# A change to a kernel

A Trainium2 kernel in raw Bass. Each change is traced through the code before it is run; then its result is given, and at the end why.

## The inputs

The reference program's inputs, by name, type and shape:

~~~text
x: float32 [64, 128, 384]
adj: float32 [64, 128, 128]
L0_gnn_W_left: float32 [2, 384, 384]
L0_gnn_W_right: float32 [2, 384, 384]
L0_gnn_W_lin: float32 [2, 384, 384]
L0_gnn_b_lin: float32 [2, 384]
L0_gnn_ln_a: float32 [2, 384]
L0_gnn_ln_b: float32 [2, 384]
L1_gnn_Wl: float32 [2, 384, 384]
L1_gnn_bl: float32 [2, 384]
L1_gnn_Ws: float32 [2, 384, 384]
L1_gnn_bs: float32 [2, 384]
L1_gnn_Wr: float32 [2, 384, 384]
L1_gnn_br: float32 [2, 384]
L1_gnn_ln_w: float32 [2, 384]
L1_gnn_ln_b: float32 [2, 384]
L2_gnn_Wq: float32 [384, 384]
L2_gnn_Wk: float32 [384, 384]
L2_gnn_Wv: float32 [384, 384]
L2_gnn_bv: float32 [384]
L2_gnn_Wo: float32 [384, 384]
L2_gnn_bo: float32 [384]
L3_gnn_W_left: float32 [384, 384]
L3_gnn_b_left: float32 [384]
L3_gnn_W_self: float32 [384, 384]
L3_gnn_b_self: float32 [384]
L3_gnn_W_right: float32 [384, 384]
L3_gnn_b_right: float32 [384]
L3_gnn_gamma: float32 [384]
L3_gnn_beta: float32 [384]
~~~

## The kernel

This version passes the check below. Parts that the changes do not touch are left out, as marked.

~~~python
from contextlib import ExitStack
import concourse.bass as bass
from concourse import mybir
F32 = mybir.dt.float32
F32R = mybir.dt.float32r
ALU = mybir.AluOpType
ACT = mybir.ActivationFunctionType
AX_X = mybir.AxisListType.X
B, S, H = 64, 128, 384
P = 128
KC = H // P
GB = 2
NIT = B // (2 * GB)
HE = H + 2
BN = 6
# ... lines 16 to 22 left out
    def sb(self, name, shape, dt=F32):
        return self.ctx.enter_context(self.nc.sbuf_tensor(self.prefix + name, [P] + shape, dt))
    def ps(self, name, shape):
        return self.ctx.enter_context(self.nc.psum_tensor(self.prefix + name, [P] + shape, F32))
    def sem(self, name):
        self.sems.append(self.nc.alloc_semaphore(self.prefix + name))
        return self.sems[-1]
class Shared:
    SLOTS = 6
    def __init__(self, nc, ctx):
        sb = lambda name, shape: ctx.enter_context(nc.sbuf_tensor(name, [P] + shape, F32))
# ... lines 34 to 40 left out
        self.xin = [sb(f"xin{p}", [GB, H]) for p in range(2)]
        self.adjin = [sb(f"adjin{p}", [GB, S]) for p in range(2)]
        self.o = [sb(f"o{p}", [GB, H]) for p in range(2)]
        self.x_loaded = [nc.alloc_semaphore(f"x_loaded{p}") for p in range(2)]
        self.adj_loaded = [nc.alloc_semaphore(f"adj_loaded{p}") for p in range(2)]
        self.stored = [nc.alloc_semaphore(f"stored{p}") for p in range(2)]
# ... lines 47 to 73 left out
def first(it):
    return isinstance(it, int) and it == 0
# ... lines 76 to 87 left out
def split_product(pe, out, his, los, rhis, rlos, first=True, close=True, late=None):
# ... lines 89 to 99 left out
def after(eng, sem, count):
    if not isinstance(count, int) or count > 0:
        eng.wait_ge(sem, count)
def gat_phase(nc, x_in, adj, b_lin, ln_a, ln_b, ln_a_cols, ln_b_cols, shared, weights, next_weights, next_adj, x_out, adj_t_out):
# ... lines 104 to 106 left out
    with ExitStack() as ctx:
# ... lines 108 to 120 left out
        xin, adjin, o = shared.xin, shared.adjin, shared.o
        x_loaded, adj_loaded, stored = shared.x_loaded, shared.adj_loaded, shared.stored
        base = shared.enter()
        xres = [m.sb(f"xres{p}", [GB, H]) for p in range(2)]
        adj_t = [m.sb(f"adj_t{p}", [GB, S]) for p in range(2)]
        masks = [m.sb(f"masks{p}", [GB, 2, S]) for p in range(2)]
        h_f = m.sb("h_f", [KC, GB, S])
        h_hi = [m.sb(f"h_hi{p}", [KC, GB, S], F32R) for p in range(2)]
        h_lo = [m.sb(f"h_lo{p}", [KC, GB, S], F32R) for p in range(2)]
# ... lines 130 to 153 left out
        ystats = m.sb("ystats", [GB, BN])
        ymv = [m.sb(f"ymv{p}", [GB, 2]) for p in range(2)]
        yv = m.sb("yv", [GB])
        yr = [m.sb(f"yr{p}", [GB]) for p in range(2)]
# ... lines 158 to 161 left out
        c_loaded = m.sem("c_loaded")
# ... lines 163 to 167 left out
        xin_free = [m.sem(f"xin_free{p}") for p in range(2)]
        tp_ready = m.sem("tp_ready")
        f_ready = m.sem("f_ready")
        hh_ready = m.sem("hh_ready")
        h_ready = m.sem("h_ready")
# ... lines 173 to 181 left out
        a_ready = m.sem("a_ready")
# ... lines 183 to 199 left out
        yst_ready = m.sem("yst_ready")
        ymv_ready = m.sem("ymv_ready")
        yv_ready = m.sem("yv_ready")
        yr_ready = m.sem("yr_ready")
        o_ready = m.sem("o_ready")
# ... lines 205 to 211 left out
        def next_of(it, k):
            return (it, (k + 1) // 2, (k + 1) % 2) if k < n - 1 else (it + 1, 0, 0)
# ... lines 214 to 265 left out
        def _(pool):
            pool.wait_ge(c_loaded, 16 * 6)
            def open_visit(it, l, p, v):
                if l == 0:
                    pool.wait_ge(adjt_ready, 2 * it + p + 1)
                    pool.sem_inc(pool_gate, 1)
                    pool.affine_select(out=masks[p][:, :, 0, :], in_=adj_t[p][:], compare_op=ALU.is_ge, fill=0.0,
                                       base=0, pattern=[[0, GB], [-1, S]], channel_multiplier=1)
                    pool.affine_select(out=masks[p][:, :, 1, :], in_=adjin[p][:], compare_op=ALU.is_gt, fill=0.0,
                                       base=0, pattern=[[0, GB], [1, S]], channel_multiplier=-1).then_inc(mask_ready, 1)
# ... lines 276 to 291 left out
            def half(it, k, has_prev, has_next):
                v = n * it + k
                pi, pl, pp = prev_of(it, k)
                ni, nl, np_ = next_of(it, k)
# ... lines 296 to 314 left out
        def _(act):
# ... lines 316 to 319 left out
            def open_visit(it, l, p, v):
                act.wait_ge(tp_ready, v + 1)
                if l == 0:
                    act.wait_ge(adjt_stored[p], 16 * it + 16)
                    act.activation(adj_t[p][:], tp[:, :, H:512], ACT.Copy).then_inc(adjt_ready, 1)
                    for b in range(GB):
                        i = act.activation(h_f[:, :, b, :], tp[:, b, 0:H].rearrange("p (c s) -> p c s", c=KC), ACT.Copy)
                else:
                    for c in range(KC):
                        i = act.activation(h_f[:, c], tp[:, :, c * P:(c + 1) * P], ACT.Relu,
                                           bias=b_cols[:, c:c + 1], scale=a_cols[:, c:c + 1])
                i.then_inc(f_ready, 1)
# ... lines 332 to 342 left out
            def keep_x(it, p, v):
                act.wait_ge(x_loaded[p], base + 16 * it + 16)
                act.wait_ge(tp_ready, v + 1)
                after(act, y_ready, 2 * it + p - 1)
                act.activation(xres[p][:], xin[p][:], ACT.Copy).then_inc(xin_free[p], 1)
# ... lines 348 to 352 left out
            def half(it, k, has_prev, has_next):
                v = n * it + k
                pi, pl, pp = prev_of(it, k)
                ni, nl, np_ = next_of(it, k)
# ... lines 357 to 378 left out
        def _(dve):
# ... lines 380 to 429 left out
            def out_stats(it, p):
                g = 2 * it + p
                dve.wait_ge(y_ready, g + 1)
                for b in range(GB):
                    dve.bn_stats(ystats[:, b], y[p][:, b]).then_inc(yst_ready, 1)
            def out_variance(it, p):
                g = 2 * it + p
                dve.wait_ge(yst_ready, GB * (g + 1))
                dve.sem_inc(dve_gate, 1)
                for b in range(GB):
                    dve.bn_aggr(ymv[p][:, b], ystats[:, b]).then_inc(ymv_ready, 1)
                dve.wait_ge(ymv_ready, GB * (g + 1))
                dve.tensor_scalar(yv[:].unsqueeze(2), ymv[p][:, :, 1:2], 1e-5, None, ALU.add).then_inc(yv_ready, 1)
            def output(it, p):
                g = 2 * it + p
                dve.wait_ge(yr_ready, g + 1)
                dve.wait_ge(stored[p], base + 16 * it + 16)
                for b in range(GB):
                    i = dve.tensor_scalar(o[p][:, b], y[p][:, b], ymv[p][:, b, 0:1], yr[p][:, b:b + 1],
                                          ALU.subtract, ALU.mult)
                i.then_inc(o_ready, 1)
            def half(it, k, has_prev, has_next):
                v = n * it + k
                pi, pl, pp = prev_of(it, k)
                ni, nl, np_ = next_of(it, k)
# ... lines 455 to 519 left out
        def _(pe):
            def open_visit(it, l, p, v):
                after(pe, f_ready, v)
                if l == 0:
                    pe.wait_ge(x_loaded[p], base + 16 * it + 16)
                    pe.wait_ge(adj_loaded[p], base + 16 * it + 16)
                    src = xin[p]
                else:
                    pe.wait_ge(tn_ready, v - 1)
                    src = tn
                for b in range(GB):
                    for c in range(KC):
                        i = pe.transpose(tp[:, b, c * P:(c + 1) * P], src[:, b, c * P:(c + 1) * P], ident[:])
                    if l == 0:
                        i = pe.transpose(tp[:, b, H:512], adjin[p][:, b], ident[:])
                i.then_inc(tp_ready, 1)
# ... lines 536 to 577 left out
            def half(it, k, has_prev, has_next):
                v = n * it + k
                l, p = k // 2, k % 2
                ni, nl, np_ = next_of(it, k)
# ... lines 582 to 592 left out
def digcn_phase(nc, x_in, adj_t, b_up, b_self, b_low, ln_g, ln_b, ln_g_cols, ln_b_cols, shared, next_weights, next_adj, x_out):
# ... lines 594 to 597 left out
    with ExitStack() as ctx:
# ... lines 599 to 608 left out
        xin, adjin, o = shared.xin, shared.adjin, shared.o
        x_loaded, adj_loaded, stored = shared.x_loaded, shared.adj_loaded, shared.stored
        base = shared.enter()
        xres = [m.sb(f"xres{p}", [GB, H]) for p in range(2)]
        adj_d = [m.sb(f"adj_d{p}", [GB]) for p in range(2)]
        masks = [m.sb(f"masks{p}", [GB, 2, S]) for p in range(2)]
        h_f = m.sb("h_f", [KC, GB, S])
        h_hi = [m.sb(f"h_hi{p}", [KC, GB, S], F32R) for p in range(2)]
        h_lo = [m.sb(f"h_lo{p}", [KC, GB, S], F32R) for p in range(2)]
# ... lines 618 to 624 left out
        mx = m.sb("mx", [GB])
        nb = m.sb("nb", [GB])
# ... lines 627 to 648 left out
        ystats = m.sb("ystats", [GB, BN])
        ymv = m.sb("ymv", [GB, 2])
        yv = m.sb("yv", [GB])
        yr = [m.sb(f"yr{p}", [GB]) for p in range(2)]
        ynm = [m.sb(f"ynm{p}", [GB]) for p in range(2)]
# ... lines 654 to 657 left out
        c_loaded = m.sem("c_loaded")
# ... lines 659 to 663 left out
        xin_free = [m.sem(f"xin_free{p}") for p in range(2)]
        tp_ready = m.sem("tp_ready")
        f_ready = m.sem("f_ready")
        hh_ready = m.sem("hh_ready")
        h_ready = m.sem("h_ready")
# ... lines 669 to 675 left out
        mx_ready = m.sem("mx_ready")
        nb_ready = m.sem("nb_ready")
# ... lines 678 to 684 left out
        a_ready = m.sem("a_ready")
# ... lines 686 to 701 left out
        yst_ready = m.sem("yst_ready")
        ymv_ready = m.sem("ymv_ready")
        yv_ready = m.sem("yv_ready")
        yr_ready = m.sem("yr_ready")
        ynm_ready = m.sem("ynm_ready")
        o_ready = m.sem("o_ready")
# ... lines 708 to 715 left out
        def next_of(it, k):
            return (it, (k + 1) // 2, (k + 1) % 2) if k < n - 1 else (it + 1, 0, 0)
# ... lines 718 to 761 left out
        def _(pool):
            def open_visit(it, l, p, v):
                if l == 0:
                    pool.wait_ge(adj_loaded[p], base + 16 * it + 16)
                    after(pool, au_ready, v - 1)
                    pool.sem_inc(pool_gate, 1)
                    pool.affine_select(out=masks[p][:, :, 0, :], in_=adjin[p][:], compare_op=ALU.is_gt, fill=0.0,
                                       base=0, pattern=[[0, GB], [-1, S]], channel_multiplier=1)
                    pool.affine_select(out=masks[p][:, :, 1, :], in_=adjin[p][:], compare_op=ALU.is_gt, fill=0.0,
                                       base=0, pattern=[[0, GB], [1, S]], channel_multiplier=-1).then_inc(mask_ready, 1)
# ... lines 772 to 803 left out
            def half(it, k, has_prev, has_next):
                v = n * it + k
                pi, pl, pp = prev_of(it, k)
                ni, nl, np_ = next_of(it, k)
# ... lines 808 to 827 left out
        def _(act):
# ... lines 829 to 832 left out
            def open_visit(l, v):
                act.wait_ge(tp_ready, v + 1)
                if l == 0:
                    for b in range(GB):
                        i = act.activation(h_f[:, :, b, :], tp[:, b, 0:H].rearrange("p (c s) -> p c s", c=KC), ACT.Copy)
                else:
                    for c in range(KC):
                        i = act.activation(h_f[:, c], tp[:, :, c * P:(c + 1) * P], ACT.Relu,
                                           bias=b_cols[:, c:c + 1], scale=g_cols[:, c:c + 1])
                i.then_inc(f_ready, 1)
# ... lines 843 to 854 left out
            def take_self(b, p, v):
                act.wait_ge(pj_ready, JOBS * v + LO_JOBS + b + 1)
                act.activation(vself[:, b], pj[:, (LO_JOBS + b) % RING, 0:H], ACT.Copy,
                               scale=dself[p][:, b:b + 1]).then_inc(self_taken, 1)
            def exps(it, l, p, v):
# ... lines 860 to 862 left out
                if l:
                    act.wait_ge(nb_ready, ML * 2 * it + 2 * (l - 1) + p + 1)
                for b in range(GB):
                    act.activation(e_s[:, b], us[:, 0, b], ACT.Exp, scale=1.0 / TEMPER,
                                   bias=nb[:, b:b + 1] if l else 0.0,
                                   accum_out=esum[p][:, b:b + 1]).then_inc(e_ready, 1)
            def take_transposed(it, l, p):
                c = ML * 2 * it + 2 * (l - 1) + p
                act.wait_ge(et_ready, c + 1)
                act.activation(e_t[:], us[:, 1], ACT.Copy).then_inc(et_taken, 1)
            def take_attention(v):
                act.wait_ge(au_ready, v + 1)
                act.activation(a_hi[:], au[:], ACT.Copy).then_inc(ah_ready, 1)
# ... lines 876 to 881 left out
            def keep_x(it, p, v):
                act.wait_ge(tp_ready, v + 1)
                after(act, y_ready, 2 * it + p - 1)
                act.activation(xres[p][:], xin[p][:], ACT.Copy).then_inc(xin_free[p], 1)
            def output(it, p):
                act.wait_ge(ynm_ready, 2 * it + p + 1)
                act.wait_ge(stored[p], base + 16 * it + 16)
                for b in range(GB):
                    i = act.activation(o[p][:, b], y[p][:, b], ACT.Identity, scale=yr[p][:, b:b + 1], bias=ynm[p][:, b:b + 1])
                i.then_inc(o_ready, 1)
            def half(it, k, has_prev, has_next):
                v = n * it + k
                pi, pl, pp = prev_of(it, k)
                ni, nl, np_ = next_of(it, k)
# ... lines 896 to 937 left out
            act.wait_ge(c_loaded, 16 * CONSTS)
            halves(act, L, half, last)
        @block.vector
        def _(dve):
            dve.memset(v_hi[:, :, :, H:HE].bitcast(F32), 1.0).then_inc(dconst, 1)
            dve.memset(v_lo[:, :, :, H:HE].bitcast(F32), 0.0).then_inc(dconst, 1)
            def split_weights(l):
                for w in range(3 * l, 3 * l + 3):
                    dve.wait_ge(w_hi_done, w + 1)
                    dve.tensor_tensor(w_lo[:, w], raw[:, w], w_hi[:, w].bitcast(F32), ALU.subtract).then_inc(w_ready, 1)
# ... lines 948 to 953 left out
            def open_visit(p, v):
                dve.wait_ge(hh_ready, v + 1)
                dve.tensor_tensor(h_lo[p][:], h_f[:], h_hi[p][:].bitcast(F32), ALU.subtract).then_inc(h_ready, 1)
            def row_max(it, l, p, v):
                c = ML * 2 * it + 2 * (l - 1) + p
                dve.wait_ge(us_ready, v + 1)
                dve.tensor_reduce(mx[:], us[:, 0], AX_X, ALU.max).then_inc(mx_ready, 1)
                dve.wait_ge(mx_ready, c + 1)
                dve.tensor_scalar(nb[:], mx[:], -1.0 / TEMPER, None, ALU.mult).then_inc(nb_ready, 1)
            def diagonal(it, p, v):
# ... lines 964 to 969 left out
                dve.tensor_tensor(dself[p][:], diag[:], adj_d[p][:], ALU.mult).then_inc(d_ready, 1)
            def take_f32(j, l, v):
                dve.wait_ge(pj_ready, JOBS * v + j + 1)
                dve.tensor_tensor(v_f[:, j // 2, j % 2], pj[:, j % RING, 0:H], v_bias[:, 3 * l + j % 2],
                                  ALU.add).then_inc(f32_taken, 1)
            def take_lo(j, v):
                dve.wait_ge(hi_ready, LO_JOBS * v + j + 1)
                dve.tensor_tensor(v_lo[:, j // 2, j % 2, 0:H], v_f[:, j // 2, j % 2],
                                  v_hi[:, j // 2, j % 2, 0:H].bitcast(F32), ALU.subtract).then_inc(lo_ready, 1)
            def take_attention(v):
                dve.wait_ge(ah_ready, v + 1)
                dve.tensor_tensor(a_lo[:], au[:], a_hi[:].bitcast(F32), ALU.subtract).then_inc(a_ready, 1)
            def close_sums(p, v):
                dve.wait_ge(cx_ready, v + 1)
                dve.scalar_tensor_tensor(part[:].unsqueeze(2), esum[p][:].unsqueeze(2), 1e-10, cx[:, :, H:H + 1],
                                         ALU.mult, ALU.add).then_inc(part_ready, 1)
                after(dve, tn_ready, v)
                for b in range(GB):
                    dve.wait_ge(own_ready, GB * v + b + 1)
                    dve.tensor_tensor(cn[:, b], cx[:, b, 0:H], own[:, b], ALU.add).then_inc(cn_ready, 1)
                dve.wait_ge(part_ready, v + 1)
                dve.tensor_tensor(den[:], part[:], dself[p][:], ALU.add).then_inc(den_ready, 1)
                dve.wait_ge(den_ready, v + 1)
                dve.scalar_tensor_tensor(dd[:], den[:], 1e-12, den[:], ALU.mult, ALU.mult).then_inc(dd_ready, 1)
            def close_stats(v):
                for b in range(GB):
                    dve.wait_ge(cn_ready, GB * v + b + 1)
                    dve.bn_stats(stats[:, b], cn[:, b]).then_inc(st_ready, 1)
            def close_variance(v):
                dve.wait_ge(st_ready, GB * (v + 1))
                dve.sem_inc(dve_gate, 1)
                for b in range(GB):
                    dve.bn_aggr(mv[:, b], stats[:, b]).then_inc(mv_ready, 1)
                dve.wait_ge(mv_ready, GB * (v + 1))
                dve.wait_ge(dd_ready, v + 1)
                dve.tensor_tensor(vs[:].unsqueeze(2), mv[:, :, 1:2], dd[:].unsqueeze(2), ALU.add).then_inc(vs_ready, 1)
            def shift(v):
                dve.wait_ge(rr_ready, v + 1)
                dve.scalar_tensor_tensor(nm[:].unsqueeze(2), mv[:, :, 0:1], -1.0, rr[:].unsqueeze(2), ALU.mult,
                                         ALU.mult).then_inc(nm_ready, 1)
            def residual(it, p):
                g = 2 * it + p
                after(dve, o_ready, g - 1)
                dve.wait_ge(xin_free[p], it + 1)
                dve.wait_ge(t3_ready, g + 1)
                dve.scalar_tensor_tensor(y[p][:], t3[:], 0.0, xres[p][:], ALU.max, ALU.add).then_inc(y_ready, 1)
            def out_stats(it, p):
                dve.wait_ge(y_ready, 2 * it + p + 1)
                for b in range(GB):
                    dve.bn_stats(ystats[:, b], y[p][:, b]).then_inc(yst_ready, 1)
            def out_variance(it, p):
                g = 2 * it + p
                dve.wait_ge(yst_ready, GB * (g + 1))
                dve.sem_inc(dve_gate, 1)
                for b in range(GB):
                    dve.bn_aggr(ymv[:, b], ystats[:, b]).then_inc(ymv_ready, 1)
                dve.wait_ge(ymv_ready, GB * (g + 1))
                dve.tensor_scalar(yv[:].unsqueeze(2), ymv[:, :, 1:2], 1e-5, None, ALU.add).then_inc(yv_ready, 1)
            def out_shift(it, p):
                g = 2 * it + p
                dve.wait_ge(yr_ready, g + 1)
                dve.scalar_tensor_tensor(ynm[p][:].unsqueeze(2), ymv[:, :, 0:1], -1.0, yr[p][:].unsqueeze(2), ALU.mult,
                                         ALU.mult).then_inc(ynm_ready, 1)
            def half(it, k, has_prev, has_next):
                v = n * it + k
                l, p = k // 2, k % 2
                pi, pl, pp = prev_of(it, k)
                ni, nl, np_ = next_of(it, k)
# ... lines 1038 to 1071 left out
            def last():
# ... lines 1073 to 1082 left out
                dve.tensor_tensor(t2[:], tn[:], g_row[:].unsqueeze(1).broadcast_to([P, GB, H]), ALU.mult).then_inc(t2_ready, 1)
                dve.wait_ge(t2_ready, g + 1)
                dve.tensor_tensor(t3[:], t2[:], b_row[:].unsqueeze(1).broadcast_to([P, GB, H]), ALU.add).then_inc(t3_ready, 1)
                residual(NIT - 1, 1)
                out_stats(NIT - 1, 1)
                out_variance(NIT - 1, 1)
                out_shift(NIT - 1, 1)
            adjacency_diagonal(0, 0, 0)
            open_visit(0, 0)
            split_weights(0)
            dve.wait_ge(c_loaded, 16 * CONSTS)
            halves(dve, L, half, last)
        @block.tensor
        def _(pe):
            def open_visit(it, l, p, v):
                if l == 0:
                    pe.wait_ge(x_loaded[p], base + 16 * it + 16)
                    src = xin[p]
                else:
                    pe.wait_ge(tn_ready, v - 1)
                    src = tn
                for b in range(GB):
                    for c in range(KC):
                        i = pe.transpose(tp[:, b, c * P:(c + 1) * P], src[:, b, c * P:(c + 1) * P], ident[:])
                i.then_inc(tp_ready, 1)
            def scores(v):
                pe.wait_ge(f_ready, v + 1)
                after(pe, e_ready, GB * v)
                for b in range(GB):
                    for c in range(KC):
                        i = pe.matmul(us[:, 0, b], h_f[:, c, b], h_f[:, c, b], start=(c == 0), stop=(c == KC - 1))
                i.then_inc(us_ready, 1)
            def transpose_exps(it, l, p, v):
                pe.wait_ge(e_ready, GB * (v + 1))
                after(pe, et_taken, ML * 2 * it + 2 * (l - 1) + p)
# ... lines 1118 to 1120 left out
            def project(j, it, l, p, v):
                if j == 0:
                    pe.wait_ge(h_ready, v + 1)
                if j in (1, 2):
                    after(pe, self_taken, GB * (v - 1) + j)
                else:
                    after(pe, f32_taken, LO_JOBS * v + (j - RING + 1 if j else 0))
                b, s = (j // 2, j % 2) if j < LO_JOBS else (j - LO_JOBS, 2)
                if first(it):
                    pe.wait_ge(w_ready, 3 * l + s + 1)
                w = 3 * l + s
                split_product(
                    pe, pj[:, j % RING, 0:H], [h_hi[p][:, c, b] for c in range(KC)], [h_lo[p][:, c, b] for c in range(KC)],
                    [w_hi[:, w, c] for c in range(KC)], [w_lo[:, w, c] for c in range(KC)]).then_inc(pj_ready, 1)
            def attend(v):
                after(pe, cn_ready, GB * v)
                pe.wait_ge(a_ready, v + 1)
                if first(v):
# ... lines 1139 to 1144 left out
            def half(it, k, has_prev, has_next):
                v = n * it + k
                l, p = k // 2, k % 2
                ni, nl, np_ = next_of(it, k)
# ... lines 1149 to 1155 left out
                if has_next:
                    open_visit(ni, nl, np_, v + 1)
                for j in range(4, JOBS):
                    project(j, it, l, p, v)
                attend(v)
            open_visit(0, 0, 0, 0)
            halves(pe, L, half, lambda: None)
def mha_phase(nc, x_in, adj, b_v, b_o, shared, next_weights, next_adj, x_out):
    n = 2
    HEADS = 12
    D = H // HEADS
    R = P // D
    SCALE = float(H) ** -0.5
    HJ = HEADS // 3
    with ExitStack() as ctx:
        m = Memory(nc, ctx, "mh_")
        raw, ident, mhalf_c = shared.raw, shared.ident, shared.mhalf_c
        w_count = list(shared.loads)
        w_hi = m.sb("w_hi", [4, KC, H], F32R)
        w_lo = m.sb("w_lo", [4, KC, H], F32R)
        bv_row = m.sb("bv_row", [H])
        bo_row = m.sb("bo_row", [H])
        xin, adjin, o = shared.xin, shared.adjin, shared.o
# ... lines 1179 to 1208 stand in the diff
        c_loaded = m.sem("c_loaded")
        w_hi_done = m.sem("w_hi_done")
        w_ready = m.sem("w_ready")
# ... lines 1212 to 1218 stand in the diff
        qk_taken = m.sem("qk_taken")
        v_done = m.sem("v_done")
# ... lines 1221 to 1232 stand in the diff
        p_ready = m.sem("p_ready")
        et_done = m.sem("et_done")
        et_taken = m.sem("et_taken")
        av_done = m.sem("av_done")
        oh_ready = m.sem("oh_ready")
        av_taken = m.sem("av_taken")
        wo_done = m.sem("wo_done")
        wo_taken = m.sem("wo_taken")
        yst_ready = m.sem("yst_ready")
# ... lines 1242 to 1247 stand in the diff
            return ra[:, (job + k) % 2, :]
        def e_bank(i):
            return rb[:, (i if i < 3 else i + 1) % 2, :]
        def v_bank():
            return rb[:, 1, :]
        def prev_of(it, k):
            return (it, 0) if k else (it - 1, 1)
        def next_of(it, k):
            return (it, 1) if k == 0 else (it + 1, 0)
        @block.sync
        def _(sp):
            def load_x(it, p, x=x_in, at=None):
                after(sp, xin_free[p], it)
                at = (2 * it + p) * GB if at is None else at
                sp.dma_start(xin[p][:], x[bass.ds(at, GB)].rearrange("b s h -> s b h")).then_inc(x_loaded[p], 16)
            def load_adj(it, p, a=adj, at=None):
                after(sp, a_ready, GB * R * (2 * it + p - 1))
                at = (2 * it + p) * GB if at is None else at
                sp.dma_start(adjin[p][:], a[bass.ds(at, GB)].rearrange("b s t -> s b t")).then_inc(adj_loaded[p], 16)
            def store(it, p):
                sp.wait_ge(o_ready, 2 * it + p + 1)
                g = (2 * it + p) * GB
                sp.dma_start(x_out[bass.ds(g, GB)].rearrange("b s h -> s b h"), o[p][:]).then_inc(stored[p], 16)
            sp.dma_start(bv_row[:], b_v.partition_broadcast(P)).then_inc(c_loaded, 16)
            sp.dma_start(bo_row[:], b_o.partition_broadcast(P)).then_inc(c_loaded, 16)
# ... lines 1273 to 1275 left out
            sp.wait_ge(w_ready, 4)
            shared.load(sp, next_weights)
            with sp.Fori(1, NIT - 1) as it:
                for p in range(2):
                    load_x(it + 1, p)
                    store(it - 1, p)
                    load_adj(it + 1, p)
            for p in range(2):
                sp.wait_ge(stored[p], base + 32)
                load_x(NIT, p, x_out, GB * p)
                store(NIT - 2, p)
                load_adj(NIT, p, next_adj, GB * p)
            for p in range(2):
                store(NIT - 1, p)
        @block.gpsimd
        def _(pool):
            def normalise(b, v):
                pool.wait_ge(rd_ready, GB * v + b + 1)
                for i in range(3):
# ... lines 1295 to 1317 stand in the diff
            def split_weights(*slots):
                for w in slots:
                    act.wait_ge(shared.loaded[w], 16 * w_count[w])
# ... lines 1321 to 1329 stand in the diff
                               ACT.Copy).then_inc(qk_taken, 1)
            def take_e(b, parts, v):
                for i in parts:
                    act.wait_ge(et_done, 3 * (GB * v + b) + i + 1)
                    act.activation(at[:, HJ * i:HJ * (i + 1)], e_bank(3 * b + i).rearrange("p (h s) -> p h s", h=HJ),
                                   ACT.Copy).then_inc(et_taken, 1)
            def take_o(b, k, v):
                act.wait_ge(av_done, GB * v + b + 1)
                act.activation(o_hi[:], a_bank(3 + 3 * b, k)[:, 0:H].rearrange("p (c s) -> p c s", c=KC),
                               ACT.Copy).then_inc(oh_ready, 1)
            def exps(part, b, v):
                if part == 0:
                    act.wait_ge(nb_ready, GB * v + b + 1)
# ... lines 1343 to 1356 stand in the diff
                    exps(2, 1, v - 1)
                    take_o(0, k, v - 1)
                    take_e(1, (0, 1, 2), v - 1)
                if has_next:
                    open_visit(0, v + 1, k)
                exps(0, 0, v)
                if has_prev:
                    take_o(1, k, v - 1)
                if has_next:
                    open_visit(1, v + 1, k)
                exps(1, 0, v)
                exps(2, 0, v)
            def last():
                v = n * NIT - 1
                exps(0, 1, v)
# ... lines 1372 to 1396 stand in the diff
            def scale_scores(it, b, p, v):
                dve.wait_ge(adj_loaded[p], base + 16 * it + 16)
                dve.wait_ge(sc_ready, GB * v + b + 1)
                for r in range(R):
                    dve.scalar_tensor_tensor(a_s[b][:, KC * r:KC * (r + 1)], sc[:, r, 0:KC * S].rearrange("p (c s) -> p c s", c=KC),
                                             SCALE, adjin[p][:, b].unsqueeze(1).broadcast_to([P, KC, S]),
# ... lines 1403 to 1427 stand in the diff
                                  o_hi[:].bitcast(F32), ALU.subtract).then_inc(av_taken, 1)
            def add_x(it, b, p, k, v):
# ... lines 1430 to 1477 stand in the diff
                    add_x(pi, 1, pp, k, v - 1)
# ... lines 1479 to 1508 stand in the diff
            def open_visit(it, b, p, v, k):
                if b == 0:
                    pe.wait_ge(x_loaded[p], base + 16 * it + 16)
# ... lines 1512 to 1518 stand in the diff
            def project_qk(c, k, v):
                if first(v):
                    pe.wait_ge(w_ready, 2)
                if c == 0:
                    pe.wait_ge(h_ready, GB * (v + 1))
                elif c == 1:
                    after(pe, wo_taken, GB * (v - 1))
                else:
                    pe.wait_ge(qk_taken, KC * v + 1)
                for w in range(2):
                    i = split_product(
                        pe, a_bank(c, k)[:, w * GB * S:(w + 1) * GB * S],
                        [w_hi[:, w, i, c * P:(c + 1) * P] for i in range(KC)],
                        [w_lo[:, w, i, c * P:(c + 1) * P] for i in range(KC)],
                        [h_hi[:, i].rearrange("p b s -> p (b s)") for i in range(KC)],
                        [h_lo[:, i].rearrange("p b s -> p (b s)") for i in range(KC)])
                i.then_inc(qk_done, 1)
            def project_v(b, v, has_prev):
                if has_prev:
                    pe.wait_ge(et_taken, 6 * (v - 1) + 3 * b + 2)
                else:
                    after(pe, v_taken, GB * v + b)
                if first(v):
                    pe.wait_ge(w_ready, 3)
                split_product(pe, v_bank()[:, 0:H], [h_hi[:, c, b] for c in range(KC)], [h_lo[:, c, b] for c in range(KC)],
                              [w_hi[:, 2, c] for c in range(KC)], [w_lo[:, 2, c] for c in range(KC)]).then_inc(v_done, 1)
            def scores(b, v):
                pe.wait_ge(qk_taken, KC * (v + 1))
                after(pe, a_ready, R * (GB * v + b))
                for c in range(KC):
                    for r in range(R):
# ... lines 1550 to 1552 left out
            def transpose_attention(b, parts, v, projects):
                for i in parts:
                    pe.wait_ge(p_ready, 3 * (GB * v + b) + i + 1)
                    if (b, i) == (0, 0):
                        after(pe, et_taken, 6 * v)
# ... lines 1558 to 1563 left out
                    for h in range(HJ):
                        t = pe.transpose(e_bank(3 * b + i)[:, h * S:(h + 1) * S], a_s[b][:, HJ * i + h], ident[:])
                    t.then_inc(et_done, 1)
            def attend(b, p, k, v, projects):
                pe.wait_ge(et_taken, 6 * v + 3 * b + 3)
                if b == 0:
                    if projects:
                        pe.wait_ge(qk_taken, KC * (v + 1) + 2)
                    else:
                        after(pe, wo_taken, GB * v)
                        after(pe, av_taken, GB * v)
                else:
                    pe.wait_ge(wo_taken, GB * v + 1)
                out = a_bank(3 + 3 * b, k)
                for c in range(KC):
                    for r in range(R):
                        h = R * c + r
# ... lines 1581 to 1583 left out
            def project_out(b, k, v, projects):
                pe.wait_ge(av_taken, GB * v + b + 1)
                if first(v):
# ... lines 1587 to 1589 left out
                split_product(pe, a_bank(4 + 4 * b, k)[:, 0:H], [o_hi[:, c] for c in range(KC)], [o_lo[:, c] for c in range(KC)],
                              [w_hi[:, 3, c] for c in range(KC)], [w_lo[:, 3, c] for c in range(KC)]).then_inc(wo_done, 1)
            def half(it, k, has_prev, has_next):
                v = n * it + k
                pi, pp = prev_of(it, k)
                ni, np_ = next_of(it, k)
# ... lines 1596 to 1603 left out
                if has_prev:
                    attend(0, pp, k, v - 1, True)
# ... lines 1606 to 1609 left out
                if has_next:
                    open_visit(ni, 0, np_, v + 1, k)
# ... lines 1612 to 1614 left out
                if has_prev:
                    attend(1, pp, k, v - 1, True)
# ... lines 1617 to 1675 left out
~~~

## The check

Each version is built for the chip and then run in the instruction-level simulator with its race detector on. The run must end, and the outputs must be finite and agree with the reference within bounds. A version can fail by a data race, a semaphore race, a deadlock, NaN or inf, wrong values, a read of memory that it has not written, or a refusal by the build. The simulator fills memory that was never written with NaN and refuses most reads of bytes that still belong to an earlier tile.

## Change 1, to the kernel above

~~~diff
--- before.py
+++ after.py
@@ -1179,30 +1179,28 @@
         x_loaded, adj_loaded, stored = shared.x_loaded, shared.adj_loaded, shared.stored
         base = shared.enter()
         xres = [m.sb(f"xres{p}", [GB, H]) for p in range(2)]
-        h_f = m.sb("h_f", [KC, GB, S])
         h_hi = m.sb("h_hi", [KC, GB, S], F32R)
         h_lo = m.sb("h_lo", [KC, GB, S], F32R)
         qk = m.sb("qk", [KC, 2, GB, S])
         v_s = [m.sb(f"v_s{p}", [GB, H]) for p in range(2)]
         a_s = [m.sb(f"a_s{b}", [HEADS, S]) for b in range(GB)]
         e_s = [m.sb(f"e_s{b}", [HEADS, S]) for b in range(GB)]
-        mx = [m.sb(f"mx{b}", [HEADS]) for b in range(GB)]
+        nb = [m.sb(f"nb{b}", [HEADS]) for b in range(GB)]
+        a_half = [m.sb(f"a_half{b}", [HEADS, S // 2]) for b in range(GB)]
         mn = [m.sb(f"mn{b}", [HEADS]) for b in range(GB)]
-        nb = [m.sb(f"nb{b}", [HEADS]) for b in range(GB)]
-        zero = [m.sb(f"zero{b}", [HEADS]) for b in range(GB)]
-        pad = [m.sb(f"pad{b}", [HEADS]) for b in range(GB)]
-        keep = [m.sb(f"keep{b}", [HEADS]) for b in range(GB)]
+        low = [m.sb(f"low{b}", [HEADS]) for b in range(GB)]
         esum = [m.sb(f"esum{b}", [HEADS]) for b in range(GB)]
         rec = m.sb("rec", [HEADS])
         rd = [m.sb(f"rd{b}", [HEADS]) for b in range(GB)]
         at = m.sb("at", [HEADS, S])
         o_hi = m.sb("o_hi", [KC, S], F32R)
         o_lo = m.sb("o_lo", [KC, S], F32R)
-        y = m.sb("y", [GB, H])
+        y = [m.sb(f"y{k}", [GB, H]) for k in range(n)]
         ystats = m.sb("ystats", [GB, BN])
-        ymv = m.sb("ymv", [GB, 2])
+        ymv = [m.sb(f"ymv{k}", [GB, 2]) for k in range(n)]
         yv = m.sb("yv", [GB])
         yr = m.sb("yr", [GB])
+        ynm = m.sb("ynm", [GB])
         ra = m.ps("ra", [2, 512])
         rb = m.ps("rb", [2, 512])
         sc = m.ps("sc", [R, 512])
@@ -1212,7 +1210,6 @@
         dve_gate = m.sem("dve_gate")
         xin_free = [m.sem(f"xin_free{p}") for p in range(2)]
         tp_ready = m.sem("tp_ready")
-        f_ready = m.sem("f_ready")
         hh_ready = m.sem("hh_ready")
         h_ready = m.sem("h_ready")
         qk_done = m.sem("qk_done")
@@ -1221,12 +1218,10 @@
         v_taken = m.sem("v_taken")
         sc_ready = m.sem("sc_ready")
         a_ready = m.sem("a_ready")
-        mx_ready = m.sem("mx_ready")
         nb_ready = m.sem("nb_ready")
+        half_ready = m.sem("half_ready")
         mn_ready = m.sem("mn_ready")
-        zero_ready = m.sem("zero_ready")
-        pad_ready = m.sem("pad_ready")
-        keep_ready = m.sem("keep_ready")
+        low_ready = m.sem("low_ready")
         e_ready = m.sem("e_ready")
         rec_ready = m.sem("rec_ready")
         rd_ready = m.sem("rd_ready")
@@ -1242,6 +1237,7 @@
         ymv_ready = m.sem("ymv_ready")
         yv_ready = m.sem("yv_ready")
         yr_ready = m.sem("yr_ready")
+        ynm_ready = m.sem("ynm_ready")
         o_ready = m.sem("o_ready")
         block = ctx.enter_context(nc.Block())
         def a_bank(job, k):
@@ -1295,23 +1291,42 @@
                     heads = slice(HJ * i, HJ * (i + 1))
                     pool.tensor_tensor(a_s[b][:, heads], e_s[b][:, heads],
                                        rd[b][:, heads].unsqueeze(2).broadcast_to([P, HJ, S]), ALU.mult).then_inc(p_ready, 1)
+            def halve(b, v):
+                pool.wait_ge(a_ready, R * (GB * v + b + 1))
+                pool.tensor_tensor(a_half[b][:], a_s[b][:, :, 0:S // 2], a_s[b][:, :, S // 2:S],
+                                   ALU.min).then_inc(half_ready, 1)
+            def keep_x(it, p, v):
+                pool.wait_ge(x_loaded[p], base + 16 * it + 16)
+                pool.wait_ge(tp_ready, GB * (v + 1))
+                after(pool, wo_taken, GB * (v - 1))
+                pool.tensor_tensor(xres[p][:], xin[p][:], bo_row[:].unsqueeze(1).broadcast_to([P, GB, H]),
+                                   ALU.add).then_inc(xin_free[p], 1)
             def out_norm(v):
                 pool.wait_ge(yv_ready, v + 1)
+                after(pool, ynm_ready, v)
                 pool.tensor_tensor(yr[:], yv[:], mhalf_c[:], ALU.pow).then_inc(yr_ready, 1)
             def half(it, k, has_prev, has_next):
                 v = n * it + k
+                ni, np_ = next_of(it, k)
                 if has_prev:
                     normalise(0, v - 1)
                 if not first(it):
                     out_norm(v - 2)
                 if has_prev:
+                    halve(1, v - 1)
                     normalise(1, v - 1)
+                halve(0, v)
+                if has_next:
+                    keep_x(ni, np_, v + 1)
             def last():
                 v = n * NIT - 1
                 normalise(0, v)
                 out_norm(v - 1)
+                halve(1, v)
                 normalise(1, v)
                 out_norm(v)
+            pool.wait_ge(c_loaded, 16 * 2)
+            keep_x(0, 0, 0)
             halves(pool, 1, half, last)
         @block.scalar
         def _(act):
@@ -1321,9 +1336,9 @@
                     act.activation(w_hi[:, w], raw[:, w], ACT.Copy).then_inc(w_hi_done, 1)
             def open_visit(b, v, k):
                 act.wait_ge(tp_ready, GB * v + b + 1)
-                after(act, h_ready, GB * (v - 1) + b + 1)
-                act.activation(h_f[:, :, b, :], a_bank(5 + 2 * b, k)[:, 0:H].rearrange("p (c s) -> p c s", c=KC),
-                               ACT.Copy).then_inc(f_ready, 1)
+                after(act, v_done, GB * v)
+                act.activation(h_hi[:, :, b, :], a_bank(5 + 2 * b, k)[:, 0:H].rearrange("p (c s) -> p c s", c=KC),
+                               ACT.Copy).then_inc(hh_ready, 1)
             def take_qk(c, k, v):
                 act.wait_ge(qk_done, KC * v + c + 1)
                 act.activation(qk[:, c], a_bank(c, k).rearrange("p (w b s) -> p w b s", w=2, b=GB),
@@ -1343,14 +1358,28 @@
                 for h in range(HJ * part, HJ * (part + 1)):
                     act.activation(e_s[b][:, h], a_s[b][:, h], ACT.Exp, bias=nb[b][:, h:h + 1],
                                    accum_out=esum[b][:, h:h + 1]).then_inc(e_ready, 1)
+            def out_variance(k, v):
+                act.wait_ge(ymv_ready, GB * (v + 1))
+                after(act, yr_ready, v)
+                act.activation(yv[:].unsqueeze(2), ymv[k][:, :, 1:2], ACT.Copy, bias=1e-5).then_inc(yv_ready, 1)
+            def output(it, p):
+                act.wait_ge(ynm_ready, 2 * it + p + 1)
+                act.wait_ge(stored[p], base + 16 * it + 16)
+                for b in range(GB):
+                    i = act.activation(o[p][:, b], y[p][:, b], ACT.Identity, scale=yr[:, b:b + 1], bias=ynm[:, b:b + 1])
+                i.then_inc(o_ready, 1)
             def half(it, k, has_prev, has_next):
                 v = n * it + k
+                if not first(it):
+                    out_variance(k, v - 2)
                 take_qk(0, k, v)
                 take_qk(1, k, v)
                 if has_prev:
                     take_e(0, (0, 1), v - 1)
                     exps(0, 1, v - 1)
                 take_qk(2, k, v)
+                if not first(it):
+                    output(it - 1, k)
                 if has_prev:
                     take_e(0, (2,), v - 1)
                     exps(1, 1, v - 1)
@@ -1372,25 +1401,23 @@
                 take_e(0, (0, 1, 2), v)
                 exps(1, 1, v)
                 exps(2, 1, v)
+                out_variance(0, v - 1)
                 take_o(0, 0, v)
                 take_e(1, (0, 1, 2), v)
+                output(NIT - 1, 0)
                 take_o(1, 0, v)
+                out_variance(1, v)
+                output(NIT - 1, 1)
             for b in range(GB):
                 open_visit(b, 0, -1)
             split_weights(0, 1, 2, 3)
             halves(act, 1, half, last)
         @block.vector
         def _(dve):
-            def open_visit(b, v):
-                dve.wait_ge(f_ready, GB * v + b + 1)
-                dve.tensor_copy(h_hi[:, :, b], h_f[:, :, b]).then_inc(hh_ready, 1)
+            def open_visit(b, v, k):
                 dve.wait_ge(hh_ready, GB * v + b + 1)
-                dve.tensor_tensor(h_lo[:, :, b], h_f[:, :, b], h_hi[:, :, b].bitcast(F32), ALU.subtract).then_inc(h_ready, 1)
-            def keep_x(it, p, v):
-                dve.wait_ge(x_loaded[p], base + 16 * it + 16)
-                dve.wait_ge(tp_ready, GB * (v + 1))
-                dve.tensor_tensor(xres[p][:], xin[p][:], bo_row[:].unsqueeze(1).broadcast_to([P, GB, H]),
-                                  ALU.add).then_inc(xin_free[p], 1)
+                dve.tensor_tensor(h_lo[:, :, b], a_bank(5 + 2 * b, k)[:, 0:H].rearrange("p (c s) -> p c s", c=KC),
+                                  h_hi[:, :, b].bitcast(F32), ALU.subtract).then_inc(h_ready, 1)
             def take_v(b, p, v):
                 dve.wait_ge(v_done, GB * v + b + 1)
                 dve.tensor_tensor(v_s[p][:, b], v_bank()[:, 0:H], bv_row[:], ALU.add).then_inc(v_taken, 1)
@@ -1403,25 +1430,21 @@
                                              ALU.mult, ALU.add).then_inc(a_ready, 1)
             def find_max(b, v):
                 dve.wait_ge(a_ready, R * (GB * v + b + 1))
-                dve.tensor_reduce(mx[b][:], a_s[b][:], AX_X, ALU.max).then_inc(mx_ready, 1)
-                dve.wait_ge(mx_ready, GB * v + b + 1)
-                dve.tensor_scalar(nb[b][:], mx[b][:], -1.0, None, ALU.mult).then_inc(nb_ready, 1)
+                dve.tensor_reduce(nb[b][:], a_s[b][:], AX_X, ALU.max, negate=True).then_inc(nb_ready, 1)
             def find_pads(b, v):
                 u = GB * v + b
-                dve.tensor_reduce(mn[b][:], a_s[b][:], AX_X, ALU.min).then_inc(mn_ready, 1)
+                dve.wait_ge(half_ready, u + 1)
+                dve.tensor_reduce(mn[b][:], a_half[b][:], AX_X, ALU.min).then_inc(mn_ready, 1)
                 dve.wait_ge(mn_ready, u + 1)
-                dve.tensor_scalar(zero[b][:], mn[b][:], 0.0, None, ALU.is_equal).then_inc(zero_ready, 1)
-                dve.wait_ge(zero_ready, u + 1)
-                dve.scalar_tensor_tensor(pad[b][:], mx[b][:], 0.0, zero[b][:], ALU.is_equal, ALU.mult).then_inc(pad_ready, 1)
-                dve.wait_ge(pad_ready, u + 1)
-                dve.tensor_scalar(keep[b][:], pad[b][:], -1.0, 1.0, ALU.mult, ALU.add).then_inc(keep_ready, 1)
+                dve.wait_ge(nb_ready, u + 1)
+                dve.tensor_tensor(low[b][:], nb[b][:], mn[b][:], ALU.min).then_inc(low_ready, 1)
             def sums(b, v):
                 u = GB * v + b
                 dve.wait_ge(e_ready, HEADS * (u + 1))
                 dve.reciprocal(rec[:], esum[b][:]).then_inc(rec_ready, 1)
                 dve.wait_ge(rec_ready, u + 1)
-                dve.wait_ge(keep_ready, u + 1)
-                dve.tensor_tensor(rd[b][:], rec[:], keep[b][:], ALU.mult).then_inc(rd_ready, 1)
+                dve.wait_ge(low_ready, u + 1)
+                dve.scalar_tensor_tensor(rd[b][:], low[b][:], 0.0, rec[:], ALU.is_lt, ALU.mult).then_inc(rd_ready, 1)
             def take_o(b, k, v):
                 dve.wait_ge(oh_ready, GB * v + b + 1)
                 dve.tensor_tensor(o_lo[:], a_bank(3 + 3 * b, k)[:, 0:H].rearrange("p (c s) -> p c s", c=KC),
@@ -1430,48 +1453,46 @@
                 u = GB * v + b
                 dve.wait_ge(wo_done, u + 1)
                 dve.wait_ge(xin_free[p], it + 1)
-                dve.tensor_tensor(y[:, b], a_bank(4 + 4 * b, k)[:, 0:H], xres[p][:, b], ALU.add).then_inc(wo_taken, 1)
-            def out_stats(b, v):
+                after(dve, o_ready, 2 * it + p - 1)
+                dve.tensor_tensor(y[p][:, b], a_bank(4 + 4 * b, k)[:, 0:H], xres[p][:, b], ALU.add).then_inc(wo_taken, 1)
+            def out_stats(b, p, v):
                 u = GB * v + b
                 dve.wait_ge(wo_taken, u + 1)
-                dve.bn_stats(ystats[:, b], y[:, b]).then_inc(yst_ready, 1)
+                dve.bn_stats(ystats[:, b], y[p][:, b]).then_inc(yst_ready, 1)
                 dve.wait_ge(yst_ready, u + 1)
                 dve.sem_inc(dve_gate, 1)
-                dve.bn_aggr(ymv[:, b], ystats[:, b]).then_inc(ymv_ready, 1)
-            def variance(v):
-                dve.wait_ge(ymv_ready, GB * (v + 1))
-                dve.tensor_scalar(yv[:].unsqueeze(2), ymv[:, :, 1:2], 1e-5, None, ALU.add).then_inc(yv_ready, 1)
-            def output(it, p):
+                dve.bn_aggr(ymv[p][:, b], ystats[:, b]).then_inc(ymv_ready, 1)
+            def out_shift(it, p):
                 g = 2 * it + p
                 dve.wait_ge(yr_ready, g + 1)
-                dve.wait_ge(stored[p], base + 16 * it + 16)
-                for b in range(GB):
-                    i = dve.tensor_scalar(o[p][:, b], y[:, b], ymv[:, b, 0:1], yr[:, b:b + 1], ALU.subtract, ALU.mult)
-                i.then_inc(o_ready, 1)
+                after(dve, o_ready, g)
+                dve.scalar_tensor_tensor(ynm[:].unsqueeze(2), ymv[p][:, :, 0:1], -1.0, yr[:].unsqueeze(2), ALU.mult,
+                                         ALU.mult).then_inc(ynm_ready, 1)
             def half(it, k, has_prev, has_next):
                 v = n * it + k
                 pi, pp = prev_of(it, k)
                 ni, np_ = next_of(it, k)
                 if has_prev:
                     find_pads(1, v - 1)
+                take_v(0, k, v)
+                if has_prev:
+                    sums(1, v - 1)
                 if not first(it):
-                    output(it - 1, k)
-                take_v(0, k, v)
-                if has_prev:
-                    sums(1, v - 1)
+                    out_shift(it - 1, k)
+                if has_prev:
                     take_o(0, k, v - 1)
                 scale_scores(it, 0, k, v)
                 find_max(0, v)
                 if has_prev:
                     add_x(pi, 0, pp, k, v - 1)
-                    out_stats(0, v - 1)
+                    out_stats(0, pp, v - 1)
                 take_v(1, k, v)
                 if has_next:
-                    open_visit(0, v + 1)
+                    open_visit(0, v + 1, k)
                 if has_prev:
                     take_o(1, k, v - 1)
                 if has_next:
-                    open_visit(1, v + 1)
+                    open_visit(1, v + 1, k)
                 find_pads(0, v)
                 sums(0, v)
                 if has_prev:
@@ -1479,30 +1500,25 @@
                 scale_scores(it, 1, k, v)
                 find_max(1, v)
                 if has_prev:
-                    out_stats(1, v - 1)
-                    variance(v - 1)
-                if has_next:
-                    keep_x(ni, np_, v + 1)
+                    out_stats(1, pp, v - 1)
             def last():
                 v = n * NIT - 1
                 find_pads(1, v)
-                output(NIT - 1, 0)
                 sums(1, v)
+                out_shift(NIT - 1, 0)
                 take_o(0, 0, v)
                 add_x(NIT - 1, 0, 1, 0, v)
-                out_stats(0, v)
+                out_stats(0, 1, v)
                 take_o(1, 0, v)
                 add_x(NIT - 1, 1, 1, 0, v)
-                out_stats(1, v)
-                variance(v)
-                output(NIT - 1, 1)
+                out_stats(1, 1, v)
+                out_shift(NIT - 1, 1)
             for b in range(GB):
-                open_visit(b, 0)
+                open_visit(b, 0, -1)
             for w in range(4):
                 dve.wait_ge(w_hi_done, w + 1)
                 dve.tensor_tensor(w_lo[:, w], raw[:, w], w_hi[:, w].bitcast(F32), ALU.subtract).then_inc(w_ready, 1)
             dve.wait_ge(c_loaded, 16 * 2)
-            keep_x(0, 0, 0)
             halves(dve, 1, half, last)
         @block.tensor
         def _(pe):
@@ -1512,7 +1528,7 @@
                     after(pe, qk_taken, KC * v)
                     after(pe, av_taken, GB * (v - 2) + 1)
                 else:
-                    pe.wait_ge(f_ready, GB * v + 1)
+                    pe.wait_ge(h_ready, GB * v + 1)
                 for c in range(KC):
                     i = pe.transpose(a_bank(5 + 2 * b, k)[:, c * P:(c + 1) * P], xin[p][:, b, c * P:(c + 1) * P], ident[:])
                 i.then_inc(tp_ready, 1)
~~~

### Trace

1. The diff, in order.
   - Buffers: `h_f`, `mx`, `zero`, `pad`, `keep` go; `a_half`, `low`, `ynm` come; `y` and `ymv` become pairs.
   - Semaphores: `f_ready`, `mx_ready`, `zero_ready`, `pad_ready`, `keep_ready` go; `half_ready`, `low_ready`, `ynm_ready` come.
   - Pool: gains `halve` and `keep_x`; `out_norm` gains a wait on `ynm_ready`.
   - Scalar: `open_visit` writes `h_hi` from PSUM after a `v_done` wait; gains `out_variance` and `output`.
   - Vector: `h_lo` comes from PSUM; `find_max` uses `negate=True`; `find_pads` and `sums` use `low`; `add_x` and `out_stats` are indexed by p; `out_shift` replaces `variance` and `output`; `half` and `last` are reordered.
   - Tensor: `open_visit` with b=1 waits `h_ready`, not `f_ready`.

2. Does the keep flag still mean the same? `low = min(nb, mn)` with nb = -max. It is below 0 when max > 0 or min < 0, so it is 0 only when max and min are both 0. That is the old pad case, and `is_lt` gives the old keep value. `a_half` has the minimum of the two 64-wide halves, so its row minimum equals that of `a_s`. Values agree.

3. Is `a_s` or `a_half` overwritten too early? `halve(b, v)` waits `a_ready >= R*(2v+b+1)`. `normalise(b, v)` writes `a_s` after `rd_ready`, which lies behind `low_ready`, `mn_ready` and `half_ready` on Vector. The next `scale_scores(b, v+1)` follows `find_pads(b, v)`, which waited `half_ready` and `mn_ready`. Both overwrites are ordered.

4. Are the new direct PSUM reads safe? `a_bank(5, k)` and `a_bank(7, k)` have the same parity, hence one bank. Scalar reads it, increments `hh_ready`, and Vector reads it only after `dve.wait_ge(hh_ready, ...)`, so these two reads do not collide. The Trainium skill page on PSUM makes even read against read on one bank and quadrant an error. Tensor's b=1 transpose waits `h_ready >= 2v+1`, behind both reads. The next `project_qk(0)` waits `h_ready >= 2(v+1)`, behind both b=1 reads. No conflict here.

5. Is `h_hi` overwritten while Tensor reads it? For visit v+1 Scalar waits `v_done >= 2(v+1)`, the second `project_v` of visit v, and `h_lo` follows through `hh_ready`. The place of `project_v` in Tensor's `half` is left out, so its progress against `open_visit` is not decided by printed lines.

6. Does `keep_x` keep `xres` and `xin` ordered? For v=2 it waits `wo_taken >= 2`, both additions of visit 0, the last readers of `xres[0]`. It waits `tp_ready >= 6`, all transposes of visit 2, before freeing `xin[0]`. `bo_row` is covered by `c_loaded >= 32`. Pool touches SBUF only. Ordered.

7. The output chain's counts. `out_variance(k, v)` waits `ymv_ready >= 2(v+1)` and `yr_ready >= v`, so `yv` is safe. `out_norm(v)` waits `yv_ready >= v+1` and `ynm_ready >= v`. `add_x` for group g waits `o_ready >= g-1`, behind output g-2, which used the same `y[p]`. `out_shift` for g waits `o_ready >= g`, protecting `ynm`. These counts match the data they guard.

8. Does the queue placement let those waits be met? Scalar's new `half` for visit v runs: `out_variance(k, v-2)`, `take_qk(0)`, `take_qk(1)`, `take_e(0, (0, 1), v-1)`, `exps(0, 1, v-1)`, `take_qk(2)`, `output(it-1, k)`, then `take_e(0, (2,), v-1)`, `exps(1, 1, v-1)`, `exps(2, 1, v-1)`. The signature is `exps(part, b, v)`, and the loop covers `range(HJ*part, HJ*(part+1))` with HJ = 12//3 = 4. So only heads 0 to 3 of batch 1 are issued before `output`; heads 4 to 11 come after it.

9. What does Vector issue? Its order is `find_pads(1, v-1)`, `take_v(0, k, v)`, `sums(1, v-1)`, `out_shift(it-1, k)`. `sums` begins with `dve.wait_ge(e_ready, HEADS * (u + 1))`, u = 2(v-1)+1, so it needs 24v.

10. First trips. With v=0 and v=1, `first(it)` is true and neither `output` nor `out_shift` is called. `sums(1, 0)` at v=1 waits 24. Scalar has 12 from batch 0, then 4, 4, 4 from batch 1, with no output between them. This trip passes that point.

11. Trip v=2 (it=1, k=0).
   - `e_ready` starts with 24 for visit 0 and 12 for batch 0 of visit 1, that is 36. `exps(0, 1, 1)` brings it to 40.
   - Scalar then reaches `output(0, 0)`, whose first wait is `ynm_ready >= 2*0+0+1 = 1`.
   - The only increment of `ynm_ready` is in `out_shift`. No earlier half called it, so the count is 0.
   - Vector's `out_shift(0, 0)` is behind `sums(1, 1)`, which waits `e_ready >= 12*4 = 48`.
   - The missing 8 increments are `exps(1, 1, 1)` and `exps(2, 1, 1)`, behind Scalar's blocked `output`.

12. Can something else supply either count? `e_ready` is incremented only by Scalar's exponentials, one per head, and `ynm_ready` only by Vector. The queues execute their waits in program order, and the Trainium skill's GPSIMD/TensorE pages name Scalar and Vector as strict FIFO. Pool's `out_norm(0)` can raise `yr_ready` to 1, but Vector never reaches the instruction that uses it. The cycle closes: output, `ynm_ready`, `out_shift`, `sums`, `e_ready`, later `exps`, output.

13. Middle and last trips. At v=10 the numbers would be `ynm_ready` 8 against a needed 9, and `e_ready` 232 against 240: the same cycle. In `last()`, all three `exps(., 1, v)` precede `output(NIT-1, 0)`, so that part has no such cycle.

14. Weighing. The old Vector-side output ran before `sums` and depended on no Scalar instruction placed this way. The cycle of step 11 is certain on every schedule at the first trip with it >= 1 in this phase. The unseen Tensor order of step 5 is only a possible concern, and the data and bank accesses checked are ordered. The forecast is a hang at visit 2 of the attention phase, with Scalar at `ynm_ready` and Vector at `e_ready`.

Verdict before the run: it deadlocks (chance of passing: 3 in 100).

### Result

The version was refused by the build.

~~~text
AssertionError: tensor_tensor on nc.gpsimd: min with in0 dt.float32, in1 dt.float32 and out dt.float32 has no Pool-engine datapath: with a floating-point out the Pool engine runs only pow, or add, subtract and mult on floating-point inputs (neuron-cc: NCC_IBIR766 "the Pool engine only supports pow/add/subtract/mult for float TensorTensor", or NCC_IXCG966 / NCC_IXCG083 when in0 is a 32- or 64-bit integer); use nc.vector.tensor_tensor
  line 1330, in _: halves(pool, 1, half, last)
  line 79, in halves: half(0, k, k > 0, True)
  line 1318, in half: halve(0, v)
  line 1296, in halve: pool.tensor_tensor(a_half[b][:], a_s[b][:, :, 0:S // 2], a_s[b][:, :, S // 2:S],
~~~

## Trying a fix

The build refuses `halve`: `ALU.min` in `pool.tensor_tensor`, with `in0`, `in1` and `out` all float32, has no Pool datapath. Pool may run only pow, add, subtract and mult there. The change introduced this line; the other printed Pool `tensor_tensor` calls use add, mult or pow. The minimum can run on Vector instead. `find_pads` can reduce `a_s` directly: `find_max` already waited on `a_ready`, and `mn_ready` still precedes overwriting. This makes `a_half` and `half_ready` needless, while `low` stays. The refusal also hides steps 11 and 12: `output` blocks the last eight exponentials, and `sums` blocks `out_shift`. Putting `out_shift` before `take_v` removes that edge, because its `yr_ready` and `o_ready` counts come from work already ahead of `output`.

~~~diff
--- before.py
+++ after.py
@@ -1187,5 +1187,4 @@
         e_s = [m.sb(f"e_s{b}", [HEADS, S]) for b in range(GB)]
         nb = [m.sb(f"nb{b}", [HEADS]) for b in range(GB)]
-        a_half = [m.sb(f"a_half{b}", [HEADS, S // 2]) for b in range(GB)]
         mn = [m.sb(f"mn{b}", [HEADS]) for b in range(GB)]
         low = [m.sb(f"low{b}", [HEADS]) for b in range(GB)]
@@ -1220,5 +1219,4 @@
         a_ready = m.sem("a_ready")
         nb_ready = m.sem("nb_ready")
-        half_ready = m.sem("half_ready")
         mn_ready = m.sem("mn_ready")
         low_ready = m.sem("low_ready")
@@ -1292,8 +1290,4 @@
                     pool.tensor_tensor(a_s[b][:, heads], e_s[b][:, heads],
                                        rd[b][:, heads].unsqueeze(2).broadcast_to([P, HJ, S]), ALU.mult).then_inc(p_ready, 1)
-            def halve(b, v):
-                pool.wait_ge(a_ready, R * (GB * v + b + 1))
-                pool.tensor_tensor(a_half[b][:], a_s[b][:, :, 0:S // 2], a_s[b][:, :, S // 2:S],
-                                   ALU.min).then_inc(half_ready, 1)
             def keep_x(it, p, v):
                 pool.wait_ge(x_loaded[p], base + 16 * it + 16)
@@ -1314,7 +1308,5 @@
                     out_norm(v - 2)
                 if has_prev:
-                    halve(1, v - 1)
                     normalise(1, v - 1)
-                halve(0, v)
                 if has_next:
                     keep_x(ni, np_, v + 1)
@@ -1323,5 +1315,4 @@
                 normalise(0, v)
                 out_norm(v - 1)
-                halve(1, v)
                 normalise(1, v)
                 out_norm(v)
@@ -1434,6 +1425,5 @@
             def find_pads(b, v):
                 u = GB * v + b
-                dve.wait_ge(half_ready, u + 1)
-                dve.tensor_reduce(mn[b][:], a_half[b][:], AX_X, ALU.min).then_inc(mn_ready, 1)
+                dve.tensor_reduce(mn[b][:], a_s[b][:], AX_X, ALU.min).then_inc(mn_ready, 1)
                 dve.wait_ge(mn_ready, u + 1)
                 dve.wait_ge(nb_ready, u + 1)
@@ -1475,10 +1465,9 @@
                 if has_prev:
                     find_pads(1, v - 1)
-                take_v(0, k, v)
-                if has_prev:
-                    sums(1, v - 1)
                 if not first(it):
                     out_shift(it - 1, k)
-                if has_prev:
+                take_v(0, k, v)
+                if has_prev:
+                    sums(1, v - 1)
                     take_o(0, k, v - 1)
                 scale_scores(it, 0, k, v)
~~~

No Pool minimum remains, and the row minimum is unchanged. At visit 2, `out_shift(0, 0)` now needs only `yr_ready` 1, so `ynm_ready` reaches 1, `output` passes and the last exponentials can bring `e_ready` to 48. No buffer grows and no count changes. The main risk is the left-out Tensor order around `project_v` and the new `v_done` wait, plus another build refusal in the later engine blocks. Passing is likelier than not. Chance of passing: 77 in 100.

The patched version passed the check.

The pass confirms that the build accepts the patched version and that the check finds no hang in it; it was not run on a chip. The patch cures the refusal and adds no semaphore wait. It gives up Pool's share of the minimum: Vector again reduces all 128 columns of `a_s`. Moving `out_shift` was not tested alone, so the run does not prove that it was needed.

## Why change 1 failed

The deciding rule is the one in the build's message: with a floating-point output, a Pool `tensor_tensor` runs only pow, or add, subtract and mult on floating-point inputs. `halve` asked for `ALU.min` with float32 inputs and output. Before the change the row minimum was a Vector `tensor_reduce`, which that rule does not touch. The other hazard follows from in-order queues: a wait must not stand ahead of increments on its own queue that its supplier needs first.

On a chip. The build refuses this version, so no program exists and nothing reaches a chip.

The trace in hindsight. Steps 2 and 3 visited `halve` but took its operation on Pool as runnable. They tested its meaning and its ordering, not the operation against the engine, and no other step did. The Pool `tensor_tensor` calls printed before the change used only `ALU.mult` and `ALU.pow`. That is a hint to check, not the rule.

The deadlock of steps 8 to 12 was not run, since the build stopped first. Its count holds on the printed lines: 24 + 12 + 4 = 40 of 48 on `e_ready`, and 0 of 1 on `ynm_ready`. Step 14 erred in taking the hang as the fault met first. Step 12 also credited the GPSIMD page with the FIFO statement for Scalar and Vector; the TensorE and PSUM pages make it.

To carry over. When a change adds a Pool `tensor_tensor`, check its ALU operation together with the input and output dtypes against what the build allows on Pool, before tracing semaphores. A build refusal comes ahead of any hang found by counting.
